# A change to a kernel

A Trainium2 kernel in raw Bass. Each change is traced through the code before it is run; then its result is given, and at the end why.

## The inputs

From the reference program:

~~~python
kernel_name = 'mk_perceiver_d1_seqx_r2_679ff5'
~~~

The reference program's inputs, by name, type and shape:

~~~text
x: float32 [16, 64, 512]
ctx_1024: float32 [16, 1601, 512]
L0_xattn_w_q: float32 [512, 512]
L0_xattn_w_kv: float32 [512, 64]
L0_xattn_w_concat: float32 [512, 512]
L0_attn_W_in: float32 [2112, 512]
L0_attn_dw_weight: float32 [1024, 4]
L0_attn_dw_bias: float32 [1024]
L0_attn_W_bc: float32 [4096, 1024]
L0_attn_W_out: float32 [512, 1024]
L0_attn_skip: float32 [1024]
L0_attn_A_log: float32 [32, 32]
L0_attn_dt_bias: float32 [32]
L0_ffn_prototypes: float32 [32, 512]
L0_ffn_B: float32 [32, 16, 512]
L0_ffn_A: float32 [32, 512, 16]
L0_ffn_bias: float32 [32, 512]
L0_ffn_temp: float32 []
~~~

## The kernel

This version passes the check below. Parts that the changes do not touch are left out, as marked.

~~~python
import numpy as np
import concourse.bass as bass
from concourse import mybir
from contextlib import ExitStack
F32 = mybir.dt.float32
F16 = mybir.dt.float16
U32 = mybir.dt.uint32
ALU = mybir.AluOpType
ACT = mybir.ActivationFunctionType
AX = mybir.AxisListType
P = 128
B, T, D = 16, 64, 512
TOK = B * T
NKEY = 1601
H, DH = 16, 32
DC = D // P
KT = -(-NKEY // P)
BLK = [(0, 401)] + [(401 + 400 * i, 400) for i in range(3)]
DI, SH, SN = 1024, 32, 32
VC = DI // P
NG = 8
HT = TOK // 2
HB = B // 2
PG = 2
NPASS = NG // PG
CS = 2
ST = T // CS
HS = HB * CS
NS = PG * HS
NP, RK = 32, 16
XS, WS = 16.0, 256.0
UNS = 1.0 / (XS * WS)
QB = (2, 3, 6, 7)
MS = 256.0
SC = 1.0 / (XS * XS * DH ** 0.5)
EPS = 1e-5
CH = D * D // P
HCHUNKS = 2 + 2 * NG + 2 + 2
NCHUNK = 4 + HCHUNKS
SEQ = [0, 1] + 2 * list(range(2, 2 + HCHUNKS)) + [2 + HCHUNKS, 3 + HCHUNKS]
FIRST, PIECES = 4, 2 * NCHUNK
ITEMS = 36
V_STEP = 2
DS, AS = 4096.0, 16.0
EARLY = ST // 4
LOG1P = [(-1.0) ** (k + 1) / k for k in range(1, 9)]
def wait(eng, sem, n):
    if isinstance(n, int) and n <= 0:
        return
    eng.wait_ge(sem, n)
def build(nc, x_in, ctx_in, w_in, wkv_in, wp_in, proto_in, protot_in, bias_in, conv_in, dwb_in, skip_in, alog_in,
          dtb_in, temp_in, out):
    es = ExitStack()
    with es:
        def sb(name, shape, dt=F32):
            return es.enter_context(nc.sbuf_tensor(name, shape, dt))
        def sem(name):
            return es.enter_context(nc.semaphore(name))
        x = sb("x", [P, 8, D])
        ident = sb("ident", [P, P])
        ones = sb("ones", [P, P])
        head_ones = sb("head_ones", [P, P])
        causal = sb("causal", [P, T])
        wkv = sb("wkv", [P, DC, 2 * DH])
        wp = sb("wp", [P, DC, 64])
        wph, wpl = sb("wph", [P, DC, 64], F16), sb("wpl", [P, DC, 64], F16)
# ... lines 67 to 82 left out
        io = sb("io", [P, NP])
        rstd = sb("rstd", [P, 8])
        wst = sb("wst", [P, 2, CH // 2])
        wh, wl = sb("wh", [P, 2, CH], F16), sb("wl", [P, 2, CH], F16)
        words = 39900
        arena = sb("arena", [P, words])
        cursor = [0]
        def carve(n, dt=F32):
            a = cursor[0]
            cursor[0] += n
            assert cursor[0] <= words, cursor
            v = arena[:, a:a + n]
            return v if dt == F32 else v.bitcast(dt)
        ctx = [carve(DC * NKEY).rearrange("p (c k) -> p c k", c=DC) for _ in range(2)]
        qs = carve(B * H * T // 2, F16)
        ks = [carve(802, F16) for _ in range(2)]
        vt = carve(1602)
        vv = [carve(KT * DH).rearrange("p (k n) -> p k n", k=KT) for _ in range(2)]
        pr = [carve(2 * 512) for _ in range(2)]
        oth = carve(DC * TOK // 2, F16).rearrange("p (c t) -> p c t", c=DC)
        otl = carve(DC * TOK // 2, F16).rearrange("p (c t) -> p c t", c=DC)
        rl = carve(DC * T).rearrange("p (c t) -> p c t", c=DC)
        on = [carve(DC * T).rearrange("p (c t) -> p c t", c=DC) for _ in range(2)]
        mxp = carve(8 * 4).rearrange("p (i k) -> p i k", i=8)
        mx = carve(8)
        eye8 = carve(8 * P)[0:8, :].rearrange("p (i n) -> p i n", i=8)
        xn_a = carve(2 * D).rearrange("p (u d) -> p u d", u=2)
        cursor[0] = DC * NKEY
        xah = carve(DC * TOK // 2, F16).rearrange("p (c t) -> p c t", c=DC)
        xal = carve(DC * TOK // 2, F16).rearrange("p (c t) -> p c t", c=DC)
        cursor[0] = 0
        xbh = carve(DC * HT // 2, F16).rearrange("p (c t) -> p c t", c=DC)
        xbl = carve(DC * HT // 2, F16).rearrange("p (c t) -> p c t", c=DC)
        val = carve(VC * HT).rearrange("p (v t) -> p v t", v=VC)
        vh = carve(VC * HT // 2, F16).rearrange("p (v t) -> p v t", v=VC)
        vl = carve(VC * HT // 2, F16).rearrange("p (v t) -> p v t", v=VC)
        ut0 = cursor[0]
# ... lines 120 to 168 left out
        hl = carve(2 * DC * P // 2, F16).rearrange("p (u c t) -> p u c t", u=2, c=DC)
        ps = es.enter_context(nc.psum_tensor("ps", [P, 8, 512], F32))
        w16 = nc.dram_tensor("w16", (NCHUNK, 2, P, CH), F16, kind="Internal").ap()
        s_x = [sem("x_first_half_loaded"), sem("x_second_half_loaded")]
        s_wkv, s_small, s_proto = sem("wkv_loaded"), sem("small_loaded"), sem("proto_loaded")
        s_late = sem("proto_rows_loaded")
        s_ctx = [sem("ctx0_loaded"), sem("ctx1_loaded")]
        s_wld = [sem("weight_piece0_loaded"), sem("weight_piece1_loaded")]
        s_wout = [sem("split_piece0_stored"), sem("split_piece1_stored")]
        s_w16 = [sem("split_chunk0_loaded"), sem("split_chunk1_loaded")]
        s_whi, s_wsc, s_wlo = sem("weight_hi"), sem("weight_scaled"), sem("weight_lo")
        s_pool, s_dve, s_act = sem("pool_step"), sem("dve_step"), sem("act_step")
        s_const, s_cdve, s_cact = sem("pool_constants"), sem("dve_constants"), sem("act_constants")
        ln_sems = [[sem(f"ln{k}_{n}") for n in ("var", "std", "xn", "tr", "hi", "lo")] for k in range(6)]
        s_q, s_qhi, s_qlo = sem("q_products"), sem("q_hi"), sem("q_lo")
        s_item, s_itemfree, s_khi = sem("item_ready"), sem("item_used"), sem("k_hi")
        s_mx, s_s2, s_exp, s_pv = sem("maxima"), sem("scores"), sem("probs"), sem("probs_used")
        s_pvfree = sem("sums_read")
        s_rl = sem("reciprocals")
        s_oh, s_ol, s_y, s_x1 = sem("attn_hi"), sem("attn_lo"), sem("concat_products"), sem("x1")
        s_vp, s_cv, s_silu = sem("value_products"), sem("conv_done"), sem("value_f32")
        s_vhi, s_vlo = sem("value_hi"), sem("value_lo")
        s_ut, s_utc = sem("value_transposed"), sem("ut_ready")
        s_pp, s_pe1, s_pdr = sem("param_products"), sem("param_exp"), sem("dt_k_ready")
        s_bc, s_bcc = sem("coef_broadcast"), sem("coef_ready")
        s_rec = sem("recurrence_step")
        s_bp, s_raw = sem("bc_products"), sem("bc_copied")
        s_sq, s_ss, s_lg, s_rn = sem("bc_squared"), sem("sum_of_squares"), sem("norm_log"), sem("norm_ready")
        s_cm, s_pdz = sem("conv_last_tap"), sem("params_zeroed")
        s_normed, s_drive = sem("bc_normed"), sem("b_with_dt")
        s_det, s_dinv = sem("determinant"), sem("inverse_determinant")
        s_bt, s_k, s_kk, s_yp, s_yv = sem("b_ready"), sem("kernel_products"), sem("kernel_masked"), sem("y_products"), sem("y_ready")
        s_ct = sem("c_ready")
        s_kh, s_ye = sem("kernels_of_two_heads"), sem("y_of_even_batches")
        s_gp, s_gs, s_gy, s_ghi, s_glo = sem("gate_products"), sem("gate_silu"), sem("gated"), sem("gated_hi"), sem("gated_lo")
        s_oq, s_op, s_xo = sem("out_first_half"), sem("out_products"), sem("x2")
        s_xx, s_pb = sem("x_squares"), sem("p2_broadcast")
        s_xp, s_d2, s_sqd, s_dif, s_e, s_wn = sem("proto_products"), sem("dist2"), sem("dist"), sem("dist_shift"), sem("weights_exp"), sem("router_ready")
        s_iota = sem("iota")
        s_wtt, s_wt = sem("router_transposed"), sem("router_t")
        s_hp, s_hw, s_ht, s_hhi, s_hlo = sem("h_products"), sem("h_weighted"), sem("h_transposed"), sem("h_hi"), sem("h_lo")
        s_fp, s_fo, s_out = sem("ffn_products"), sem("x3"), sem("out_stored")
        LN = [(xn_a, (0, 1)), (xn_a, (4, 5)), (xn_b, (6, 7)), (xn_b, (6, 7)), (xn_c, (4, 5)), (xn_c, (0, 1))]
        block = es.enter_context(nc.Block())
        def chunk_at(half, n):
            return 2 + half * HCHUNKS + n
        def chunk_used(s):
            if s < 2:
                return (s_q, s_y)[s], 8
            half, n = divmod(s - 2, HCHUNKS)
            if half == 2:
                return (s_hp, s_fp)[n], 8
            if n < 2:
                return s_vp, 8 * half + 4 * (n + 1)
            if n < 2 + 2 * NG:
                return s_bp, 4 * NG * half + 2 * (n - 1)
            if n < 4 + 2 * NG:
                return s_gp, 8 * half + 4 * (n - 1 - 2 * NG)
            return (s_oq, s_op)[n - 4 - 2 * NG], 4 * (half + 1)
        def weights_there(pe, s):
            if s < 2:
                pe.wait_ge(s_wlo, 2 * (s + 1))
            else:
                pe.wait_ge(s_w16[s % 2], 32 * (s // 2))
        def split3(pairs):
            (ah, al), (bh, bl) = pairs
            return [(ah, bh), (ah, bl), (al, bh)]
        @block.sync
        def _(sp):
            for t in range(8):
                sp.dma_start(x[:, t, :], x_in[t]).then_inc(s_x[t // 4], 16)
            def weight_piece(q):
                wait(sp, s_wlo, q - 1)
                sp.dma_start(wst[:, q % 2, :], w_in[q // 2, :, (q % 2) * (CH // 2):(q % 2 + 1) * (CH // 2)]
                             ).then_inc(s_wld[q % 2], 16)
            def split_out(q):
                c, r = divmod(q, 2)
                cols = slice(r * (CH // 2), (r + 1) * (CH // 2))
                sp.wait_ge(s_wlo, q + 1)
                sp.dma_start(w16[c, 0, :, cols], wh[:, 0, cols]).then_inc(s_wout[r], 16)
                sp.dma_start(w16[c, 1, :, cols], wl[:, 0, cols]).then_inc(s_wout[r], 16)
# ... lines 250 to 263 left out
            def split_some(n):
                for q in range(*n):
                    split_out(q)
                    if q + 2 < PIECES:
                        weight_piece(q + 2)
# ... lines 269 to 289 left out
        def _(pool):
            n = [0]
            def link(ins):
                n[0] += 1
                ins.then_inc(s_pool, 1)
                pool.wait_ge(s_pool, n[0])
            nc.gpsimd.iota(io[:, :], pattern=[[1, NP]], base=0, channel_multiplier=0,
                           allow_small_or_imprecise_dtypes=True).then_inc(s_iota, 1)
            pool.wait_ge(s_iota, 1)
            link(nc.gpsimd.memset(ident[:, :], 0.0))
# ... lines 300 to 312 left out
            for q in range(PIECES):
# ... lines 314 to 320 left out
                elif q >= FIRST:
                    pool.wait_ge(s_wout[r], 32 * (c - 2))
                nc.gpsimd.tensor_scalar(wh[:, d, lo], st, WS, 0.0, ALU.mult, ALU.add).then_inc(s_whi, 1)
                pool.wait_ge(s_whi, q + 1)
                nc.gpsimd.tensor_scalar(st, st, WS, 0.0, ALU.mult, ALU.add).then_inc(s_wsc, 1)
                pool.wait_ge(s_wsc, q + 1)
                nc.gpsimd.tensor_tensor(wl[:, d, lo], st, wh[:, d, lo], ALU.subtract).then_inc(s_wlo, 1)
# ... lines 328 to 332 left out
        def _(pe):
            mm = nc.tensor.matmul
            def bank(b):
                return ps[:, b, :]
            def layer_norm(k):
                var, stdd, xnr, tr, hi, lo = ln_sems[k]
                xn, banks = LN[k]
                for i in range(4):
                    pe.wait_ge(xnr, i + 1)
                    wait(pe, hi, i - 1)
                    wait(pe, lo, i - 1)
                    for c in range(DC):
                        last = nc.tensor.transpose(bank(banks[i % 2])[:, c * P:(c + 1) * P],
                                                   xn[:, i % 2, c * P:(c + 1) * P], ident[:, :])
                    last.then_inc(tr, 1)
            pe.wait_ge(s_const, 4)
            layer_norm(0)
            W = wh[:, 0, :].rearrange("p (c n) -> p c n", c=DC), wl[:, 0, :].rearrange("p (c n) -> p c n", c=DC)
            weights_there(pe, 0)
            for u in range(8):
# ... lines 353 to 359 left out
                for a, b in ((W[0], xah), (W[0], xal), (W[1], xah)):
                    for c in range(DC):
                        last = mm(bank(QB[m])[:, :], a[:, c, m * P:(m + 1) * P], b[:, c, n2 * HT:(n2 + 1) * HT],
                                  start=(k == 0), stop=(k == 3 * DC - 1))
                        k += 1
                last.then_inc(s_q, 1)
            def item_bank(b, p):
                wait(pe, s_itemfree, ITEMS * b + p - 2)
                return bank(5 + p % 3)
            def kv(b, u, p, first):
                if p == 0:
                    pe.wait_ge(s_ctx[u], first)
                o = item_bank(b, p)
                for c in range(DC):
                    for r in range(2):
                        k0, n = BLK[2 * p + r]
                        last = mm(o[64 * r:64 * r + 64, 0:n], wkv[:, c, :], ctx[u][:, c, k0:k0 + n],
                                  start=(c == 0), stop=(c == DC - 1))
                last.then_inc(s_item, 1)
            def v_there(b):
                item_bank(b, 2)
                wait(pe, s_khi, 4 * (b + 1))
            def v_turn(b):
                o = bank(7)
                for kt in range(KT):
                    nk = min(P, NKEY - kt * P)
                    last = nc.tensor.transpose(o[0:nk, 32 * kt:32 * kt + 32], vt[96:128, kt * P:kt * P + nk],
                                               ident[96:128, 96:128])
                last.then_inc(s_item, 1)
            def s1(b, u, i, part):
                for blk in (2 * part, 2 * part + 1):
                    k0, n = BLK[blk]
                    o = item_bank(b, 3 + 4 * i + blk)
                    if i == 0 and blk == 0:
                        wait(pe, s_itemfree, ITEMS * b + 2)
                    mm(o[:, 0:n], qs[0:96, bass.ds(b * 1024 + i * P, P)], ks[u][0:96, k0:k0 + n],
                       start=True, stop=True).then_inc(s_item, 1)
            def turn_max(b):
                o = item_bank(b, 35)
                wait(pe, s_mx, b + 1)
                nc.tensor.transpose(o[0:8, 0:P], mx, ident[:, :]).then_inc(s_item, 1)
            def prepare(b, u, kt, first, product):
                if kt < 2:
                    kv(b, u, kt, first)
                if V_STEP < kt <= V_STEP + 8:
                    s1(b, u, kt - V_STEP - 1, 0)
                product()
                if V_STEP < kt <= V_STEP + 8:
                    s1(b, u, kt - V_STEP - 1, 1)
                if kt == V_STEP + 9:
                    turn_max(b)
            def s2(b, u, kt):
                k = KT * b + kt
                s = (KT * u + kt) % 2
                nk = min(P, NKEY - kt * P)
                wait(pe, s_exp, k - 1)
                if kt == 0:
                    wait(pe, s_itemfree, ITEMS * (b + 1))
                for q in range(2):
                    last = mm(ps[0:nk, 2 * s + q, :], ks[u][0:104, kt * P:kt * P + nk],
                              qs[0:104, bass.ds(b * 1024 + q * 512, 512)], start=True, stop=True)
                last.then_inc(s_s2, 1)
            def pv(b, u, kt):
                k = KT * b + kt
                s = (KT * u + kt) % 2
                nk = min(P, NKEY - kt * P)
                wait(pe, s_exp, k + 1)
                if kt == 0:
                    wait(pe, s_pvfree, b)
                for k, a in enumerate((vv[u][0:nk, kt, :], ones[0:nk, 0:DH])):
                    for j in range(4):
                        last = mm(ps[32 * j:32 * j + 32, 4, 256 * k:256 * k + 256].rearrange("p (c t) -> p c t", c=DC), a,
                                  pr[s][0:nk, :].rearrange("p (c j t) -> p c j t", c=DC, j=4)[:, :, j, :],
                                  start=(kt == 0 and k == 0), stop=(kt == KT - 1 and k == 1))
                last.then_inc(s_pv, 1)
            def batch(b, u, nxt):
                s2(b, u, 0)
                for kt in range(KT):
                    turn = nxt is not None and kt == V_STEP + 1
                    if turn:
                        v_there(b + 1)
                    if kt + 1 < KT:
                        s2(b, u, kt + 1)
                    if turn:
                        v_turn(b + 1)
                    if nxt is not None:
                        prepare(b + 1, 1 - u, kt, nxt, lambda: pv(b, u, kt))
                    else:
                        pv(b, u, kt)
            pe.wait_ge(s_wkv, 16)
            wait(pe, s_qlo, 8)
            for kt in range(KT):
                if kt == V_STEP + 1:
                    v_there(0)
                    v_turn(0)
                prepare(0, 0, kt, 16, lambda: None)
            batch(0, 0, 16)
            batch(1, 1, 32)
# ... lines 458 to 464 left out
            for t in range(8):
# ... lines 466 to 469 left out
                for a, b in ((oth, Wc[0]), (oth, Wc[1]), (otl, Wc[0])):
                    for c in range(DC):
                        last = mm(bank(t % 2), a[:, c, t * P:(t + 1) * P], b[:, c, :],
                                  start=(k == 0), stop=(k == 3 * DC - 1))
                        k += 1
                last.then_inc(s_y, 1)
            def wide(half, n, v, dst, done):
# ... lines 477 to 483 left out
                for a, b in ((hi, xbh), (hi, xbl), (lo, xbh)):
                    for c in range(DC):
                        last = mm(dst, a[:, c, cols], b[:, c, :], start=(k == 0), stop=(k == 3 * DC - 1))
                        k += 1
                last.then_inc(done, 1)
            def params(hf):
                layer_norm(2 + hf)
                pe.wait_ge(ln_sems[2 + hf][4], 4)
                pe.wait_ge(ln_sems[2 + hf][5], 4)
                pe.wait_ge(s_cact, 2)
                pe.wait_ge(s_cdve, 4)
                k = 0
                for a, b in ((wph, xbh), (wph, xbl), (wpl, xbh)):
                    for c in range(DC):
                        last = mm(ps[0:64, 4, :], a[:, c, :], b[:, c, :], start=(k == 0), stop=(k == 3 * DC - 1))
                        k += 1
                last.then_inc(s_pp, 1)
            def spread(hf, p, m, o):
                wait(pe, s_bcc, 3 * PG * (NPASS * hf + p) + m - 1)
                g, j = divmod(m, 3)
                c0 = (PG * p + g) * P
                mm(o, (sel_a, sel_1, sel_1)[j][0:96, c0:c0 + P], pd[0:96, j % 2, :], start=True, stop=True).then_inc(s_bc, 1)
            def first_spread(hf):
                wait(pe, s_pdr, hf + 1)
                for m in range(3 * PG):
                    spread(hf, 0, m, bank(6 + m % 2))
            pe.wait_ge(s_x1, 8)
            params(0)
            for hf in range(2):
# ... lines 513 to 521 left out
                for n in range(8):
                    vq, bp = divmod(n, 4)
                    pe.wait_ge(s_silu, 8 * hf + 4 * vq + 4)
                    wait(pe, s_utc, 8 * hf + n - 1)
                    for c in range(4):
                        last = nc.tensor.transpose(bank(6 + n % 2)[:, c * P:(c + 1) * P],
                                                   val[:, 4 * vq + c, bp * P:(bp + 1) * P], ident[:, :])
                    last.then_inc(s_ut, 1)
                pe.wait_ge(s_vhi, 8 * (hf + 1))
                pe.wait_ge(s_vlo, 8 * (hf + 1))
                def bc(g, j):
                    G = NG * hf + g
# ... lines 534 to 547 left out
                def ss(g, j):
                    n = 4 * (NG * hf + g) + j
                    pe.wait_ge(s_sq, n + 1)
                    wait(pe, s_lg, n)
                    mm(bank(4), head_ones[:, :], sq[j % 2], start=True, stop=True).then_inc(s_ss, 1)
                def kernels(g):
                    G = NG * hf + g
# ... lines 555 to 573 left out
                def outputs(g):
                    G = NG * hf + g
# ... lines 576 to 593 left out
                    def spread_two(k):
                        if g % PG == 0 and p < NPASS:
                            for m in (2 * k, 2 * k + 1):
                                spread(hf, p, m, bank(6 + m % 2))
# ... lines 598 to 656 left out
            pe.wait_ge(s_pb, 1)
            mm(ps[:, 6, 0:NP], ones[0:NP, :], p2d[0:NP, :], start=True, stop=True).then_inc(s_pb, 1)
            for k in (4, 5):
                pe.wait_ge(ln_sems[k][4], 4)
                pe.wait_ge(ln_sems[k][5], 4)
            for t in range(8):
                k = 0
                for a, b in ((xch, pth), (xch, ptl), (xcl, pth)):
                    for c in range(DC):
                        last = mm(ps[:, 7, t * NP:(t + 1) * NP], a[:, c, t * P:(t + 1) * P], b[:, c, :],
                                  start=(k == 0), stop=(k == 3 * DC - 1))
                        k += 1
# ... lines 669 to 672 left out
            def h_tile(t):
                wait(pe, s_hw, t - 1)
                k = 0
                for a, b in ((xch, Wb[0]), (xch, Wb[1]), (xcl, Wb[0])):
                    for c in range(DC):
                        last = mm(bank(t % 2), a[:, c, t * P:(t + 1) * P], b[:, c, :], start=(k == 0), stop=(k == 3 * DC - 1))
                        k += 1
                last.then_inc(s_hp, 1)
# ... lines 681 to 692 left out
            for t in range(8):
# ... lines 694 to 702 left out
                o = bank(2 + t % 2)
                mm(o, wt[0:NP, t, :], ebias, start=True, stop=False)
                pe.wait_ge(s_hhi, t + 1)
                pe.wait_ge(s_hlo, t + 1)
                k = 0
                for a, b in ((hh, Wa[0]), (hh, Wa[1]), (hl, Wa[0])):
                    for c in range(DC):
                        last = mm(o, a[:, t % 2, c, :], b[:, c, :], start=False, stop=(k == 3 * DC - 1))
                        k += 1
                last.then_inc(s_fp, 1)
        @block.scalar
        def _(act):
            n = [0]
            f = nc.scalar.activation
            def link(ins):
                n[0] += 1
                ins.then_inc(s_act, 1)
                act.wait_ge(s_act, n[0])
# ... lines 721 to 737 left out
            act.wait_ge(s_proto, 2 * 16)
            f(amat[:, :], alog[:, :], ACT.Exp).then_inc(s_cact, 1)
            f(wph[:, :, :], wp[:, :, :], ACT.Copy, scale=WS).then_inc(s_cact, 1)
            f(pth[:, :, :], proto_t[:, :, :], ACT.Copy, scale=WS).then_inc(s_cact, 1)
            for u in range(8):
                n2, m = divmod(u, 4)
                act.wait_ge(s_q, u + 1)
                for j in range(4):
                    dst = qs[0:32, :].rearrange("p (b h t) -> p b h t", b=B, h=H)[:, n2 * HB:(n2 + 1) * HB, 4 * m + j, :]
                    last = f(dst, ps[32 * j:32 * j + 32, QB[m], :].rearrange("p (b t) -> p b t", b=HB), ACT.Copy,
                             scale=1.0 / WS)
                last.then_inc(s_qhi, 1)
            def kv(b, u, p):
                if p == 0:
                    wait(act, s_pv, KT * (b - 1))
                act.wait_ge(s_item, ITEMS * b + p + 1)
                for r in range(2):
                    k0, w = BLK[2 * p + r]
                    f(ks[u][0:32, k0:k0 + w], ps[64 * r:64 * r + 32, 5 + p, 0:w], ACT.Copy, scale=XS)
                    f(vt[96:128, k0:k0 + w], ps[64 * r + 32:64 * r + 64, 5 + p, 0:w], ACT.Copy).then_inc(s_khi, 1)
            def probs(b, u, kt):
                k = KT * b + kt
                s = (KT * u + kt) % 2
                nk = min(P, NKEY - kt * P)
                wait(act, s_pv, k - 1)
                act.wait_ge(s_s2, k + 1)
                f(pr[s][0:nk, :].rearrange("p (q n) -> p q n", q=2), ps[0:nk, 2 * s:2 * s + 2, :], ACT.Exp,
                  scale=SC).then_inc(s_exp, 1)
            def attn_hi(b, u):
                wait(act, s_pvfree, b + 1)
                f(oth[:, :, bass.ds(b * T, T)], on[u], ACT.Copy, scale=XS).then_inc(s_oh, 1)
            def batch(b, u, first=False, more=True):
                for kt in range(KT):
                    probs(b, u, kt)
                    if kt == 0 and not first:
                        attn_hi(b - 1, 1 - u)
                    if more and kt < 2:
                        kv(b + 1, 1 - u, kt)
            act.wait_ge(s_cdve, 1)
            for p in range(2):
                kv(0, 0, p)
            batch(0, 0, first=True)
            batch(1, 1)
            with act.Fori(1, B // 2 - 1) as i:
                batch(2 * i, 0)
                batch(2 * i + 1, 1)
            batch(B - 2, 0)
            batch(B - 1, 1, more=False)
            attn_hi(B - 1, 1)
            def params(hf):
                wait(act, s_gp, 8 * hf)
                layer_norm(2 + hf, xbh)
                nc.scalar.preload_act_table_set("natural_log_exp_and_others")
                act.wait_ge(s_pp, hf + 1)
                f(cp[0:32, 0, :], ps[0:32, 4, :], ACT.Exp, bias=dtb[:, 0:1], scale=UNS).then_inc(s_pe1, 1)
                k = cp[0:32, 3, :]
                link(f(k, ps[32:64, 4, :], ACT.Exp, scale=-UNS))
                link(f(k, k, ACT.Ln, bias=1.0))
                f(k, k, ACT.Exp, scale=-1.0).then_inc(s_pe1, 1)
            def spread(hf, p, m):
                g, j = divmod(m, 3)
                act.wait_ge(s_bc, 3 * PG * (NPASS * hf + p) + m + 1)
                dst = coef[p % 2][:, j, g, :] if j < 2 else ndt[p % 2][:, g, :]
                f(dst, ps[:, 6 + m % 2, :], ACT.Copy, scale=(1.0 / (DS * AS), 1.0 / DS, -1.0 / DS)[j],
                  bias=(0.0, 1.0, 0.0)[j]).then_inc(s_bcc, 1)
            params(0)
            for hf in range(2):
                def last_tap(v):
                    act.wait_ge(s_vp, 8 * hf + v + 1)
                    f(raw[:, v % 2, :], ps[:, 4 + v % 2, :], ACT.Copy, scale=conv_w[:, v, 3:4]).then_inc(s_cm, 1)
# ... lines 808 to 819 left out
                for m in range(8):
                    vq, bp = divmod(m, 4)
                    act.wait_ge(s_ut, 8 * hf + m + 1)
                    f(ut[:, bp, 512 * vq:512 * vq + 512], ps[:, 6 + m % 2, :], ACT.Copy).then_inc(s_utc, 1)
                nc.scalar.preload_act_table_set("natural_log_exp_and_others")
                for g in range(NG):
                    G = NG * hf + g
                    p = g // PG + 1
                    def spread_two(k):
                        if g % PG == 0 and p < NPASS:
                            for m in (2 * k, 2 * k + 1):
                                spread(hf, p, m)
                    def norm(j):
                        N = 4 * G + j
                        r = rn[:, j, :]
                        act.wait_ge(s_ss, N + 1)
                        wait(act, s_normed, G)
                        if j >= 2:
                            wait(act, s_ct, G)
                        f(r, ps[:, 4, :], ACT.Ln, bias=tiny[:, 0:1]).then_inc(s_lg, 1)
                        act.wait_ge(s_lg, N + 1)
                        link(f(r, r, ACT.Exp, scale=0.5))
                        link(f(r, r, ACT.Ln, bias=tiny[:, 1:2]))
                        f(r, r, ACT.Exp, scale=-1.0).then_inc(s_rn, 1)
                    for j in range(4):
                        N = 4 * G + j
# ... lines 846 to 848 left out
                        if j < 2:
                            wait(act, s_drive, G)
                        else:
                            wait(act, s_bt, G)
                            wait(act, s_ct, G)
# ... lines 854 to 863 left out
                    link(f(d[:, 1, :], d[:, 1, :], ACT.Ln))
                    link(f(d[:, 1, :], d[:, 1, :], ACT.Exp, scale=-1.0))
                    f(d[:, 0, :], d[:, 1, :], ACT.Copy, scale=-1.0).then_inc(s_dinv, 1)
                for v in range(VC):
# ... lines 868 to 871 left out
                for v in range(VC):
                    if v == 4 and hf == 0:
                        params(1)
                    act.wait_ge(s_gy, 8 * hf + v + 1)
# ... lines 876 to 886 left out
            act.wait_ge(s_dif, 1)
            f(ew, ds, ACT.Exp, scale=nit[:, 3:4]).then_inc(s_e, 1)
            for q in range(2):
                act.wait_ge(s_wtt, q + 1)
# ... lines 891 to 898 left out
        def _(dve):
            n = [0]
            V = nc.vector
            def link(ins):
                n[0] += 1
                ins.then_inc(s_dve, 1)
                dve.wait_ge(s_dve, n[0])
            def moments(k, ready):
                tiles = range(4 * (k % 2), 4 * (k % 2) + 4)
                for i in tiles:
                    ready(i)
                    link(V.bn_stats(stats[:, i, :], x[:, i, :]))
                    link(V.bn_aggr(mv[:, i, :], stats[:, i, :]))
                V.tensor_scalar(rstd[:, tiles[0]:tiles[0] + 4], mv[:, tiles[0]:tiles[0] + 4, 1], EPS, None,
                                ALU.add).then_inc(ln_sems[k][0], 1)
            def normalise(k, hi_t, lo_t, t0=0):
                var, stdd, xnr, tr, hi, lo = ln_sems[k]
# ... lines 916 to 919 left out
                def normed(i):
                    wait(dve, tr, i - 1)
                    if k >= 4:
                        wait(dve, s_xx, t0 + i - 1)
                    V.tensor_scalar(xn[:, i % 2, :], x[:, x0 + i, :], mv[:, x0 + i, 0:1], rstd[:, x0 + i:x0 + i + 1],
                                    ALU.subtract, ALU.mult).then_inc(xnr, 1)
# ... lines 926 to 938 left out
            for h in range(4):
                link(V.memset(head_ones[32 * h:32 * h + 32, 32 * h:32 * h + 32], 1.0))
            link(V.memset(ones[:, :], 1.0))
            link(V.memset(sel_1[:, :], 0.0))
            for k in range(2):
                moments(k, lambda i: dve.wait_ge(s_x[k], 4 * 16))
                normalise(k, xah, xal, 4 * k)
            for u in range(2):
                last = V.memset(ks[u][96:104, 0:NKEY], MS)
            last.then_inc(s_cdve, 1)
            for u in range(8):
                n2, m = divmod(u, 4)
                dve.wait_ge(s_qhi, u + 1)
                view = [qs[32 * r:32 * r + 32, :].rearrange("p (b h t) -> p b h t", b=B, h=H)[:, n2 * HB:(n2 + 1) * HB]
                        for r in range(3)]
                V.tensor_copy(view[1][:, :, 4 * m:4 * m + 4, :], view[0][:, :, 4 * m:4 * m + 4, :])
                for j in range(4):
                    h = 4 * m + j
                    last = V.scalar_tensor_tensor(view[2][:, :, h, :], ps[32 * j:32 * j + 32, QB[m], :].rearrange(
                        "p (b t) -> p b t", b=HB), 1.0 / WS, view[0][:, :, h, :], ALU.mult, ALU.subtract)
                last.then_inc(s_qlo, 1)
            def attn_lo(b, u):
                dve.wait_ge(s_oh, b + 1)
                cols = bass.ds(b * T, T)
                V.scalar_tensor_tensor(otl[:, :, cols], on[u], XS, oth[:, :, cols], ALU.mult, ALU.subtract).then_inc(s_ol, 1)
            def prepare(b, u, low=False):
                for p, (k0, w) in enumerate(BLK):
                    r = p % 2
                    dve.wait_ge(s_khi, 4 * b + p + 1)
                    last = V.scalar_tensor_tensor(ks[u][32:64, k0:k0 + w], ps[64 * r:64 * r + 32, 5 + p // 2, 0:w], XS,
                                                  ks[u][0:32, k0:k0 + w], ALU.mult, ALU.subtract)
                    last = V.tensor_copy(ks[u][64:96, k0:k0 + w], ks[u][0:32, k0:k0 + w])
                    if r:
                        last.then_inc(s_itemfree, 1)
                if low:
                    attn_lo(b - 2, u)
                dve.wait_ge(s_item, ITEMS * b + 3)
                wait(dve, s_pv, KT * (b - 1))
                vp = ps[:, 7, 0:KT * 32].rearrange("p (k n) -> p k n", k=KT)
                V.tensor_copy(vv[u][:, 0:KT - 1, :], vp[:, 0:KT - 1, :])
                nk = NKEY - (KT - 1) * P
                last = V.tensor_copy(vv[u][0:nk, KT - 1, :], vp[0:nk, KT - 1, :])
                last.then_inc(s_itemfree, 1)
                for i in range(8):
                    for k, (k0, w) in enumerate(BLK):
                        p = 3 + 4 * i + k
                        dve.wait_ge(s_item, ITEMS * b + p + 1)
                        V.tensor_reduce(mxp[:, i, k:k + 1], ps[:, 5 + p % 3, 0:w], AX.X, ALU.max).then_inc(s_itemfree, 1)
                dve.wait_ge(s_itemfree, ITEMS * b + 35)
                V.tensor_reduce(mx, mxp, AX.X, ALU.max, negate=True).then_inc(s_mx, 1)
                dve.wait_ge(s_item, ITEMS * b + 36)
                V.tensor_tensor(qs[96:104, bass.ds(b * 1024, 1024)].rearrange("p (i n) -> p i n", i=8),
                                ps[0:8, 7, 0:P].unsqueeze(1).to_broadcast([8, 8, P]), eye8[:, :, :],
                                ALU.mult).then_inc(s_itemfree, 1)
            def finish(b, u):
                dve.wait_ge(s_pv, KT * (b + 1))
                o = ps[:, 4, :].rearrange("p (k c t) -> p k c t", k=2, c=DC)
                V.reciprocal(rl, o[:, 1]).then_inc(s_rl, 1)
                dve.wait_ge(s_rl, b + 1)
                V.tensor_tensor(on[u], o[:, 0], rl, ALU.mult).then_inc(s_pvfree, 1)
            prepare(0, 0)
            dve.wait_ge(s_const, 4)
            dve.wait_ge(s_cact, 3)
            dve.wait_ge(s_proto, 2 * 16)
            diag = ident[0:32, 0:32].unsqueeze(2).to_broadcast([32, 32, 32])
            hv = "p (h n) -> p h n"
            link(V.tensor_scalar(ah[:, :], amat[:, :], AS, None, ALU.mult))
            link(V.scalar_tensor_tensor(al[:, :], amat[:, :], AS, ah[:, :], ALU.mult, ALU.subtract))
            for row, a in ((0, ah), (32, ah), (64, al)):
                last = V.tensor_tensor(sel_a[row:row + 32, :].rearrange(hv, h=32), a[:, :].unsqueeze(1).to_broadcast([32, 32, 32]),
                                       diag, ALU.mult)
            last.then_inc(s_cdve, 1)
            V.tensor_copy(sel_1[0:32, :].rearrange(hv, h=32), diag)
            V.tensor_copy(sel_1[32:64, :].rearrange(hv, h=32), diag).then_inc(s_cdve, 1)
            V.scalar_tensor_tensor(wpl[:, :, :], wp[:, :, :], WS, wph[:, :, :], ALU.mult, ALU.subtract).then_inc(s_cdve, 1)
            V.scalar_tensor_tensor(ptl[:, :, :], proto_t[:, :, :], WS, pth[:, :, :], ALU.mult, ALU.subtract)
            link(V.tensor_scalar(nit[:, 1:2], nit[:, 0:1], -1.0, None, ALU.mult))
            link(V.tensor_tensor(nit[:, 1:2], nit[:, 0:1], nit[:, 1:2], ALU.max))
            link(V.tensor_scalar(nit[:, 1:2], nit[:, 1:2], 0.1, None, ALU.max))
            link(V.reciprocal(nit[:, 2:3], nit[:, 1:2]))
            link(V.tensor_scalar(nit[:, 3:4], nit[:, 2:3], -1.0, None, ALU.mult))
            prepare(1, 1)
            finish(0, 0)
            prepare(2, 0, low=True)
            finish(1, 1)
            with dve.Fori(1, B // 2 - 1) as i:
                prepare(2 * i + 1, 1, low=True)
                finish(2 * i, 0)
                prepare(2 * i + 2, 0, low=True)
                finish(2 * i + 1, 1)
            prepare(B - 1, 1, low=True)
            finish(B - 2, 0)
            attn_lo(B - 2, 0)
            finish(B - 1, 1)
            attn_lo(B - 1, 1)
            def attn_residual(t):
                dve.wait_ge(s_y, t + 1)
                V.scalar_tensor_tensor(x[:, t, :], ps[:, t % 2, :], UNS, x[:, t, :], ALU.mult, ALU.add).then_inc(s_x1, 1)
                dve.wait_ge(s_x1, t + 1)
            moments(2, attn_residual)
            for t in range(4, 8):
                attn_residual(t)
            def params(hf):
                dve.wait_ge(s_pe1, 2 * hf + 2)
                y, r, kd = (cp[0:32, j, :] for j in (0, 2, 3))
                if hf == 0:
                    dve.wait_ge(s_pdz, 1)
                link(V.tensor_scalar(y, y, 0.11, None, ALU.min))
                link(V.tensor_scalar(r, y, LOG1P[-1], None, ALU.mult))
                for c in LOG1P[-2::-1]:
                    link(V.scalar_tensor_tensor(r, r, c, y, ALU.add, ALU.mult))
                dt, dk = cp[0:32, 1, :], r
                link(V.tensor_scalar(dt, r, 1e-4, 0.1, ALU.max, ALU.min))
# ... lines 1052 to 1057 left out
            def start(hf, p):
                w = psi[p % 2].rearrange("p c (s k) t -> p c s k t", k=CS)
                if p:
                    dve.wait_ge(s_ct, NG * hf + PG * (p - 1))
                last = None
                for c, first, then in ((0, 0.0, 1.0), (1, 1.0, 0.0), (2, -1.0, 0.0), (3, 0.0, 1.0)):
                    V.memset(w[:, c, :, 0, 0], first)
                    last = V.memset(w[:, c, :, 1, 0], then)
                link(last)
                dve.wait_ge(s_bcc, 3 * PG * (NPASS * hf + p + 1))
            def recur(hf, p, t0, t1):
# ... lines 1069 to 1073 left out
                def at(a, t):
                    return a[:, :, :, bass.ds(t, 1)].rearrange("p r s o -> p r (s o)")
                def step(t, r):
                    q, p_, c = at(w[:, 0:2], t), at(w[:, 2:4], t), at(cj, t)
                    n_ = nd4[:, :, bass.ds(t, 1)].rearrange("p s o -> p (s o)")
                    V.tensor_tensor(rm, p_.unsqueeze(1).to_broadcast(sh), c.unsqueeze(2).to_broadcast(sh),
                                    ALU.mult).then_inc(s_rec, 1)
                    V.tensor_tensor(at(w[:, 2:4], t + 1), q, n_.unsqueeze(1).to_broadcast([P, 2, NS]),
                                    ALU.mult).then_inc(s_rec, 1)
                    dve.wait_ge(s_rec, r + 2)
                    V.tensor_tensor(w[:, :, :, bass.ds(t + 1, 1)].rearrange("p (j r) s o -> p j (r s o)", j=2),
                                    rm.rearrange("p j r s -> p j (r s)"), at(sk, t), ALU.add).then_inc(s_rec, 1)
                    dve.wait_ge(s_rec, r + 3)
                UN = 8
# ... lines 1088 to 1091 left out
            for hf in range(2):
                def split_value(v):
                    dve.wait_ge(s_vhi, 8 * hf + v + 1)
                    V.scalar_tensor_tensor(vl[:, v, :], val[:, v, :], XS, vh[:, v, :], ALU.mult, ALU.subtract).then_inc(s_vlo, 1)
                def split_gated(v):
                    dve.wait_ge(s_ghi, 8 * hf + v + 1)
                    V.scalar_tensor_tensor(vl[:, v, :], val[:, v, :], XS, vh[:, v, :], ALU.mult, ALU.subtract).then_inc(s_glo, 1)
                for v in range(VC):
# ... lines 1100 to 1102 left out
                    for k in (2, 1, 0):
                        s = 3 - k
                        ins = V.scalar_tensor_tensor(o[:, :, s:T], src[:, :, 0:T - s], conv_w[:, v, k:k + 1], o[:, :, s:T],
                                                     ALU.mult, ALU.add)
                        if k:
                            link(ins)
                        else:
                            ins.then_inc(s_cv, 1)
                    if v:
                        split_value(v - 1)
                    if v == 1 and hf == 0:
                        params(0)
                split_value(VC - 1)
# ... lines 1116 to 1118 left out
                def join(g):
                    gi = g % PG
                    w = psi[g // PG % 2][:, :, gi * HS:(gi + 1) * HS].rearrange("p c (s k) t -> p c s k t", k=CS)
                    sh = [P, 2, HB, ST]
                    a, b = (t2[:, k, :].rearrange("p (r s t) -> p r s t", r=2, t=ST) for k in range(2))
                    for c in range(2):
                        V.tensor_tensor(a, w[:, 2 * c, :, 1, 1:].unsqueeze(1).to_broadcast(sh),
                                        w[:, 0:2, :, 0, ST:].to_broadcast(sh), ALU.mult)
                        link(V.tensor_tensor(b, w[:, 2 * c + 1, :, 1, 1:].unsqueeze(1).to_broadcast(sh),
                                             w[:, 2:4, :, 0, ST:].to_broadcast(sh), ALU.mult))
                        link(V.tensor_tensor(w[:, 2 * c:2 * c + 2, :, 1, 1:], a, b, ALU.add))
                    link(V.tensor_copy(w[:, :, :, 1, 0], w[:, :, :, 0, ST]))
                def masked(g):
                    G = NG * hf + g
                    dve.wait_ge(s_k, G + 1)
                    wait(dve, s_yp, G)
                    V.tensor_tensor(kk.rearrange("p (n t) -> p n t", t=T),
                                    ps[:, 6:8, :].rearrange("p a (n t) -> p (a n) t", t=T),
                                    causal[:, :].unsqueeze(1).to_broadcast([P, 16, T]), ALU.mult).then_inc(s_kk, 1)
                def outputs(g):
                    G = NG * hf + g
                    dve.wait_ge(s_yp, G + 1)
                    V.scalar_tensor_tensor(val[:, g, :], val[:, g, :], skip[:, g:g + 1], ps[:, 5, :], ALU.mult,
                                           ALU.add).then_inc(s_yv, 1)
                def determinant(g):
                    gi = g % PG
                    w, d = (a[g // PG % 2] for a in (psi, dd))
                    sl = slice(gi * HS, (gi + 1) * HS)
                    q_, p_ = w[:, 0:2, sl, 1:ST + 1], w[:, 2:4, sl, 1:ST + 1]
                    d1 = d[:, 1, :].rearrange("p (b t) -> p b t", b=HS)
                    d0 = d[:, 0, :].rearrange("p (b t) -> p b t", b=HS)
                    wait(dve, s_dinv, NG * hf + g)
                    wait(dve, s_ct, NG * hf + g)
                    V.tensor_tensor(d0, p_[:, 0], q_[:, 1], ALU.mult)
                    link(V.tensor_tensor(d1, p_[:, 1], q_[:, 0], ALU.mult))
                    V.tensor_tensor(d1, d1, d0, ALU.subtract).then_inc(s_det, 1)
                def vectors(g):
                    G = NG * hf + g
# ... lines 1157 to 1163 left out
                    def rows(a):
                        return a.rearrange("p (b t) -> p b t", b=HS).unsqueeze(1).to_broadcast(full)
                    def v4(a):
                        return a.rearrange(bt4, b=HS)
# ... lines 1168 to 1176 left out
                    link(V.tensor_tensor(v4(t2), q0, rows(t1[:, 1, :]), ALU.mult))
                    V.tensor_tensor(bt, bt, t2, ALU.add).then_inc(s_bt, 1)
                    dve.wait_ge(s_bt, G + 1)
                    q1, p1 = q_, p_
# ... lines 1181 to 1219 left out
                def residual(t):
                    dve.wait_ge(s_op, t + 1)
                    V.scalar_tensor_tensor(x[:, t, :], ps[:, t % 4, :], UNS, x[:, t, :], ALU.mult, ALU.add).then_inc(s_xo, 1)
                if hf == 0:
                    for t in range(4):
                        residual(t)
                else:
                    def residual_there(t):
                        residual(t)
                        dve.wait_ge(s_xo, t + 1)
# ... lines 1230 to 1268 left out
            def weighted(t):
                dve.wait_ge(s_hp, t + 1)
                wait(dve, s_ht, t - 1)
                V.scalar_tensor_tensor(hw[:, t % 2, :].rearrange("p (n r) -> p n r", n=NP),
                                       ps[:, t % 2, :].rearrange("p (n r) -> p n r", n=NP), UNS,
                                       wn[:, t, :].unsqueeze(2).to_broadcast([P, NP, RK]), ALU.mult,
                                       ALU.mult).then_inc(s_hw, 1)
            weighted(0)
            for t in range(8):
# ... lines 1278 to 1283 left out
                dve.wait_ge(s_fp, t + 1)
                V.scalar_tensor_tensor(x[:, t, :], ps[:, 2 + t % 2, :], UNS, x[:, t, :], ALU.mult, ALU.add).then_inc(s_fo, 1)
def kernel(x, ctx_1024, L0_xattn_w_q, L0_xattn_w_kv, L0_xattn_w_concat, L0_attn_W_in, L0_attn_dw_weight, L0_attn_dw_bias,
           L0_attn_W_bc, L0_attn_W_out, L0_attn_skip, L0_attn_A_log, L0_attn_dt_bias, L0_ffn_prototypes, L0_ffn_B,
# ... lines 1288 to 1291 left out
    def lay(v, split, order, shape):
        return np.ascontiguousarray(a(v).reshape(split).transpose(order).reshape(shape))
# ... lines 1294 to 1321 left out
    args = [nc.dram_tensor("in_" + k, v.shape, mybir.dt.from_np(v.dtype), kind="ExternalInput").ap() for k, v in arrays.items()]
    out = nc.dram_tensor("out_x", (8, P, D), F32, kind="ExternalOutput").ap()
# ... lines 1324 to 1327 left out
~~~

## The check

Each version is built for the chip and then run in the instruction-level simulator with its race detector on. The run must end, and the outputs must be finite and agree with the reference within bounds. A version can fail by a data race, a semaphore race, a deadlock, NaN or inf, wrong values, a read of memory that it has not written, or a refusal by the build. The simulator fills memory that was never written with NaN and refuses most reads of bytes that still belong to an earlier tile.

## Change 1, to the kernel above

~~~diff
--- before.py
+++ after.py
@@ -40,6 +40,7 @@
 SEQ = [0, 1] + 2 * list(range(2, 2 + HCHUNKS)) + [2 + HCHUNKS, 3 + HCHUNKS]
 FIRST, PIECES = 4, 2 * NCHUNK
 ITEMS = 36
+PAIRS = 6
 V_STEP = 2
 DS, AS = 4096.0, 16.0
 EARLY = ST // 4
@@ -98,7 +99,7 @@
         ks = [carve(802, F16) for _ in range(2)]
         vt = carve(1602)
         vv = [carve(KT * DH).rearrange("p (k n) -> p k n", k=KT) for _ in range(2)]
-        pr = [carve(2 * 512) for _ in range(2)]
+        pr = [carve(2 * 512) for _ in range(4)]
         oth = carve(DC * TOK // 2, F16).rearrange("p (c t) -> p c t", c=DC)
         otl = carve(DC * TOK // 2, F16).rearrange("p (c t) -> p c t", c=DC)
         rl = carve(DC * T).rearrange("p (c t) -> p c t", c=DC)
@@ -184,6 +185,7 @@
         s_item, s_itemfree, s_khi = sem("item_ready"), sem("item_used"), sem("k_hi")
         s_mx, s_s2, s_exp, s_pv = sem("maxima"), sem("scores"), sem("probs"), sem("probs_used")
         s_pvfree = sem("sums_read")
+        s_sum, s_ones = sem("pair_summed"), sem("pair_sums_used")
         s_rl = sem("reciprocals")
         s_oh, s_ol, s_y, s_x1 = sem("attn_hi"), sem("attn_lo"), sem("concat_products"), sem("x1")
         s_vp, s_cv, s_silu = sem("value_products"), sem("conv_done"), sem("value_f32")
@@ -209,6 +211,8 @@
         s_hp, s_hw, s_ht, s_hhi, s_hlo = sem("h_products"), sem("h_weighted"), sem("h_transposed"), sem("h_hi"), sem("h_lo")
         s_fp, s_fo, s_out = sem("ffn_products"), sem("x3"), sem("out_stored")
         LN = [(xn_a, (0, 1)), (xn_a, (4, 5)), (xn_b, (6, 7)), (xn_b, (6, 7)), (xn_c, (4, 5)), (xn_c, (0, 1))]
+        def pr_slot(u, kt):
+            return (kt + 2 * u) % 4
         block = es.enter_context(nc.Block())
         def chunk_at(half, n):
             return 2 + half * HCHUNKS + n
@@ -421,17 +425,30 @@
                 last.then_inc(s_s2, 1)
             def pv(b, u, kt):
                 k = KT * b + kt
-                s = (KT * u + kt) % 2
+                s = pr_slot(u, kt)
                 nk = min(P, NKEY - kt * P)
                 wait(pe, s_exp, k + 1)
                 if kt == 0:
                     wait(pe, s_pvfree, b)
-                for k, a in enumerate((vv[u][0:nk, kt, :], ones[0:nk, 0:DH])):
-                    for j in range(4):
-                        last = mm(ps[32 * j:32 * j + 32, 4, 256 * k:256 * k + 256].rearrange("p (c t) -> p c t", c=DC), a,
-                                  pr[s][0:nk, :].rearrange("p (c j t) -> p c j t", c=DC, j=4)[:, :, j, :],
-                                  start=(kt == 0 and k == 0), stop=(kt == KT - 1 and k == 1))
-                last.then_inc(s_pv, 1)
+                for j in range(4):
+                    last = mm(ps[32 * j:32 * j + 32, 4, 0:256].rearrange("p (c t) -> p c t", c=DC), vv[u][0:nk, kt, :],
+                              pr[s][0:nk, :].rearrange("p (c j t) -> p c j t", c=DC, j=4)[:, :, j, :],
+                              start=(kt == 0), stop=False)
+                if kt < KT - 1:
+                    last.then_inc(s_pv, 1)
+                if kt >= 2 and kt % 2 == 0:
+                    pair_sums(b, u, kt // 2 - 1)
+                if kt == KT - 1:
+                    column_sums(s, nk, True).then_inc(s_pv, 1)
+            def column_sums(s, nk, stop):
+                for j in range(4):
+                    last = mm(ps[32 * j:32 * j + 32, 4, 256:512].rearrange("p (c t) -> p c t", c=DC), ones[0:nk, 0:DH],
+                              pr[s][0:nk, :].rearrange("p (c j t) -> p c j t", c=DC, j=4)[:, :, j, :],
+                              start=False, stop=stop)
+                return last
+            def pair_sums(b, u, m):
+                wait(pe, s_sum, PAIRS * b + m + 1)
+                column_sums(pr_slot(u, 2 * m), P, False).then_inc(s_ones, 1)
             def batch(b, u, nxt):
                 s2(b, u, 0)
                 for kt in range(KT):
@@ -759,9 +776,15 @@
                 k = KT * b + kt
                 s = (KT * u + kt) % 2
                 nk = min(P, NKEY - kt * P)
-                wait(act, s_pv, k - 1)
+                bp, kp = (b, kt - 4) if kt >= 4 else (b - 1, (10, 11, 12, 9)[kt])
+                if kp % 2 == 0 and kp < KT - 1:
+                    wait(act, s_ones, PAIRS * bp + kp // 2 + 1)
+                else:
+                    wait(act, s_pv, KT * bp + kp + 1)
+                    if kp < KT - 1:
+                        wait(act, s_sum, PAIRS * bp + kp // 2 + 1)
                 act.wait_ge(s_s2, k + 1)
-                f(pr[s][0:nk, :].rearrange("p (q n) -> p q n", q=2), ps[0:nk, 2 * s:2 * s + 2, :], ACT.Exp,
+                f(pr[pr_slot(u, kt)][0:nk, :].rearrange("p (q n) -> p q n", q=2), ps[0:nk, 2 * s:2 * s + 2, :], ACT.Exp,
                   scale=SC).then_inc(s_exp, 1)
             def attn_hi(b, u):
                 wait(act, s_pvfree, b + 1)
@@ -961,7 +984,12 @@
                 dve.wait_ge(s_oh, b + 1)
                 cols = bass.ds(b * T, T)
                 V.scalar_tensor_tensor(otl[:, :, cols], on[u], XS, oth[:, :, cols], ALU.mult, ALU.subtract).then_inc(s_ol, 1)
-            def prepare(b, u, low=False):
+            def pair_sum(b, u, m):
+                wait(dve, s_exp, KT * b + 2 * m + 2)
+                wait(dve, s_pv, KT * b + 2 * m + 1)
+                even, odd = pr[pr_slot(u, 2 * m)], pr[pr_slot(u, 2 * m + 1)]
+                V.tensor_tensor(even, even, odd, ALU.add).then_inc(s_sum, 1)
+            def prepare(b, u, low=False, sums=True):
                 for p, (k0, w) in enumerate(BLK):
                     r = p % 2
                     dve.wait_ge(s_khi, 4 * b + p + 1)
@@ -979,11 +1007,17 @@
                 nk = NKEY - (KT - 1) * P
                 last = V.tensor_copy(vv[u][0:nk, KT - 1, :], vp[0:nk, KT - 1, :])
                 last.then_inc(s_itemfree, 1)
+                if sums:
+                    pair_sum(b - 1, 1 - u, 0)
                 for i in range(8):
                     for k, (k0, w) in enumerate(BLK):
                         p = 3 + 4 * i + k
                         dve.wait_ge(s_item, ITEMS * b + p + 1)
                         V.tensor_reduce(mxp[:, i, k:k + 1], ps[:, 5 + p % 3, 0:w], AX.X, ALU.max).then_inc(s_itemfree, 1)
+                    if sums and i % 2 == 0:
+                        pair_sum(b - 1, 1 - u, i // 2 + 1)
+                if sums:
+                    pair_sum(b - 1, 1 - u, PAIRS - 1)
                 dve.wait_ge(s_itemfree, ITEMS * b + 35)
                 V.tensor_reduce(mx, mxp, AX.X, ALU.max, negate=True).then_inc(s_mx, 1)
                 dve.wait_ge(s_item, ITEMS * b + 36)
@@ -996,7 +1030,7 @@
                 V.reciprocal(rl, o[:, 1]).then_inc(s_rl, 1)
                 dve.wait_ge(s_rl, b + 1)
                 V.tensor_tensor(on[u], o[:, 0], rl, ALU.mult).then_inc(s_pvfree, 1)
-            prepare(0, 0)
+            prepare(0, 0, sums=False)
             dve.wait_ge(s_const, 4)
             dve.wait_ge(s_cact, 3)
             dve.wait_ge(s_proto, 2 * 16)
@@ -1029,6 +1063,8 @@
             prepare(B - 1, 1, low=True)
             finish(B - 2, 0)
             attn_lo(B - 2, 0)
+            for m in range(PAIRS):
+                pair_sum(B - 1, 1, m)
             finish(B - 1, 1)
             attn_lo(B - 1, 1)
             def attn_residual(t):
~~~

### Trace

1. Hunks in order.
 - `PAIRS = 6`: a new constant.
 - `pr` grows from two to four carved [128, 1024] fp32 buffers in `arena`.
 - `s_sum` and `s_ones` are new semaphores.
 - `pr_slot(u, kt)` returns `(kt + 2 * u) % 4`.
 - PE `pv`: value products go to bank 4 columns 0:256. The ones products become `column_sums` on columns 256:512, once per pair through `pair_sums` (waits `s_sum`, increments `s_ones`) and once for kt = 12. `s_pv` is incremented in one of two places.
 - ACT `probs`: the wait `s_pv >= k - 1` is replaced by waits on `s_ones`, `s_pv` and `s_sum`; the destination is `pr[pr_slot(u, kt)]`.
 - DVE: the new `pair_sum` adds the odd buffer into the even one. It is called inside `prepare` for batch b - 1, with `sums=False` for the first call, and in a loop before the last `finish`.

2. Space. In words: ctx 12808, qs 8192, ks 1604, vt 1602, vv 832, pr 4096, oth and otl 4096, rl 256, on 512, mxp and mx 40, eye8 1024, xn_a 1024. The total is 36086, below `words = 39900`, so this first layout's assert holds. The overlays that restart at `cursor[0] = 0` do not depend on pr's size.

3. Slots. For u = 0 the last four tiles kt = 9, 10, 11, 12 sit in slots 1, 2, 3, 0. The next batch has u = 1, so kt = 0, 1, 2, 3 take slots 2, 3, 0, 1, whose last users are 10, 11, 12, 9. The tuple `(10, 11, 12, 9)` matches. For u = 1 the last four sit in 3, 0, 1, 2 and the next batch takes 0, 1, 2, 3: again 10, 11, 12, 9.

4. Does ACT overwrite a slot still in use? For an even kp below 12 the last reader is the pair's ones product, and `wait(act, s_ones, PAIRS * bp + kp // 2 + 1)` covers it. The DVE add and the value product precede that through `s_sum` and through the add's own `s_pv` wait. For an odd kp, `s_pv` covers the value product and `s_sum` the add. For kp = 12, `s_pv` is incremented on its ones product. In batch 0 with kt below 4, bp = -1 and the targets are 0, -1 and 0, 0, -3 and -1, all skipped by `wait`. No unordered overwrite is found.

5. Is the in-place add ordered with the value product that reads `even`? `wait(dve, s_pv, KT * b + 2 * m + 1)` requires pv of kt = 2m to be complete. `wait(dve, s_exp, KT * b + 2 * m + 2)` requires both halves to be written. The odd half is only read by both sides. All operands are fp32 in SBUF on 128 partitions, and tile 12, the short one, is in no pair.

6. PSUM bits. At kt = 0 each j uses `start=True` on its own quadrant, which clears that quadrant's bits over the whole bank, as the Trainium skill's PSUM page states. The first `column_sums` comes at kt = 2 with `start=False`, finds clear bits in columns 256:512 and overwrites. Later ones add: six pairs plus tile 12 cover all 13 tiles. `s_pv` still rises 13 per batch: 12 from value products, one from the last sums.

7. Can each new wait be met, given the two queues' order? PE first. In `batch(0, 0, 16)` the loop runs as follows.
 - kt = 0: s2 of tile 1, then `prepare(1, 1, 0, ...)` issues kv p = 0 and pv(0).
 - kt = 1: s2 of tile 2, kv p = 1, pv(1).
 - kt = 2: `turn` is `kt == V_STEP + 1`, that is kt == 3, so it is false. s2 of tile 3 follows, then `prepare` with kt = 2 runs neither kv (`kt < 2`) nor s1 (`V_STEP < kt`), then pv(2).
 - pv(2) satisfies `kt >= 2 and kt % 2 == 0` and calls `pair_sums(0, 0, 0)`, which waits for `s_sum >= 1`.
 - kt = 3, later on the same queue: `v_there(1)` and `v_turn(1)`.

8. What raises `s_sum` to 1? Only `pair_sum(0, 0, 0)` on DVE. `prepare(0, 0, sums=False)` does not call it, so the first call is in `prepare(1, 1)`, after
 `dve.wait_ge(s_item, ITEMS * b + 3)`
 with b = 1, that is `s_item >= 39`.

9. Count `s_item`. Batch 0's preparation gives 2 (kv) + 1 (v_turn) + 32 (s1) + 1 (turn_max) = 36, which agrees with `ITEMS`. During batch 0 the kv at kt = 0 and kt = 1 bring it to 38. The 39th increment is `last.then_inc(s_item, 1)` in `v_turn(1)`, which PE issues at kt = 3. PE is held at kt = 2, so `s_item` stays at 38, DVE never reaches `pair_sum`, and `s_sum` stays at 0.

10. Might another order break this cycle? PE's wait stands in its own instruction stream ahead of the kt = 3 transposes. The Trainium skill's TensorE page allows only LDWEIGHTS to be pulled ahead and keeps matmuls in program order, so `v_turn` cannot pass the blocked product. On DVE, described there as strict FIFO, `pair_sum` stands after the `s_item` wait. ACT increments neither semaphore. The items that DVE can still serve (the `s_khi` work and the two `s_itemfree` increments) release nothing that PE waits for here.

11. Would the old code have stood at this point? There pv(2) waited only on `s_exp`, so kt = 3 was always reached. The new edge from DVE back into pv(2) closes the loop, and later pairs are not the trouble: pair 1, used at kt = 4, needs the items of i = 0, issued around pv(3).

12. Does anything fail earlier? Up to pv(2) the changed accesses are ACT writes into fresh slots 0 to 3 and value products behind `s_exp`; these are ordered. The partly omitted code (overlays after the first layout, layer_norm, normalise) cannot be judged, but the printed cycle does not depend on it.

13. Weighing: slots, reuse waits and bank bits hold. The cycle PE pv(0, 0, 2) → `s_sum` 1 → DVE `s_item` 39 → PE `v_turn(1)` is certain on every schedule and is met in the first batch. The forecast is a deadlock.

Verdict before the run: it deadlocks (chance of passing: 3 in 100).

### Result

The version deadlocked.

~~~text
DeadlockException: Deadlock detected!
simulate(): machine quiescent with 23 timeline(s) still parked — deadlock:
  Core 0: PE waits for DVE, DVE waits for PE.
  The program has branches, so an instruction said to be still to come may never run.
  Core 0: PE is stuck at I-1259 (Matmult, kernel.py:445): pair_summed (Sem170) is 0 and must be >= 1. DVE I-10214 (TensorTensor, kernel.py:991) would add 1, but comes 3 instructions after I-10210, where DVE is stuck; 35 more instructions would add to it.
  Core 0: DVE is stuck at I-10210 (TensorCopy, kernel.py:1006): item_ready (Sem162) is 38 and must be >= 39. PE I-1280 (Matmult, kernel.py:390) would add 1, but comes 19 instructions after I-1259, where PE is stuck; 177 more instructions would add to it.
  Core 0: SP is stuck at I-148 (DMACopy, kernel.py:279): item_ready (Sem162) is 38 and must be >= 74. PE I-1280 (Matmult
~~~

## Trying a fix

Steps 7 to 10 found it: PE I-1259 is `pair_sums(0, 0, 0)` at `pair_summed` 0; DVE I-10210 is the `vv[1]` copy behind `item_ready` 39, which `v_turn(1)`, I-1280, would supply. The first `pair_sum` must precede that item wait on DVE.

~~~diff
--- before.py
+++ after.py
@@ -1001,4 +1001,6 @@
                 if low:
                     attn_lo(b - 2, u)
+                if sums:
+                    pair_sum(b - 1, 1 - u, 0)
                 dve.wait_ge(s_item, ITEMS * b + 3)
                 wait(dve, s_pv, KT * (b - 1))
@@ -1008,6 +1010,4 @@
                 last = V.tensor_copy(vv[u][0:nk, KT - 1, :], vp[0:nk, KT - 1, :])
                 last.then_inc(s_itemfree, 1)
-                if sums:
-                    pair_sum(b - 1, 1 - u, 0)
                 for i in range(8):
                     for k, (k0, w) in enumerate(BLK):
~~~

Pair 0 now needs only tile 1's exp and tile 0's value product, both available before PE's kt = 2. Pairs 1 to 4 follow items issued by kt = 3, 5, 7, 9 and are used one tile later; pair 5 precedes `s_mx` and needs exp 11, which pv(11) also needs before `turn_max`. Counts and space are unchanged. The risk left is an omitted overlay or load that relied on the old arena offsets. Chance of passing: 85 in 100.

The patched version passed the check.

The pass confirms that the patch cures the cycle; it was not run on a chip. The copy into `vv[u]` now stands behind the first add. "must precede that item wait" is too strong: PE could issue pair 0's ones product in pv(3), after `v_turn`. "needs only" leaves out the `s_khi` waits and, with `low=True`, `attn_lo`'s `s_oh` wait. The left-out overlays gave no failure.

## Why change 1 failed

The deciding rule comes from the code: each queue held its own wait ahead of the increment that the other waited for. Before the change pv(2) waited for ACT alone, which kept DVE's item wait harmless.

A chip would hang too, though this was not run: the Trainium skill says matmuls stay in program order and VectorE is strict FIFO, so neither engine can pass its wait.

The trace in hindsight. Steps 7 to 9 decided it and hold: the PE wait, its source on DVE, and the item count. Step 11's remark that pair 1 is not the trouble holds as well: i = 0's four items are issued at kt = 3, before pv(4). The patched version keeps the slot map, the `s_ones` and `s_sum` reuse waits and the `start=False` sums, so its pass bears out steps 3 to 6 for the checker. Step 12 left the partly omitted code unjudged, and the finding did not rest on it. No second fault showed.

To carry over. When a change makes one engine wait in mid-stream for a new increment on another, list every wait that stands before that increment in the other queue. Check that none of them needs, directly or through a third engine, something that the waiting engine issues only after its own new wait, counting the first trip in numbers.
